# A change to a kernel

A Trainium2 kernel in raw Bass. Each change is traced through the code before it is run; then its result is given, and at the end why.

## The inputs

From the reference program:

~~~python
kernel_name = 'mk_hybrid_d1_jaxref_r4_de6e15'
~~~

The reference program's inputs, by name, type and shape:

~~~text
L0_attn_a_x: float32 [8, 512, 256]
L0_attn_a_ln1_g: float32 [256]
L0_attn_a_ln1_b: float32 [256]
L0_attn_a_ln2_g: float32 [256]
L0_attn_a_ln2_b: float32 [256]
L0_attn_a_rms_w: float32 [256]
L0_attn_a_in_proj_w: float32 [256, 512]
L0_attn_a_conv_w: float32 [256, 4]
L0_attn_a_conv_b: float32 [256]
L0_attn_a_x_proj_w: float32 [256, 96]
L0_attn_a_dt_proj_w: float32 [64, 256]
L0_attn_a_dt_proj_b: float32 [256]
L0_attn_a_A_log: float32 [256, 16]
L0_attn_a_D_param: float32 [256]
L0_attn_a_out_proj_w: float32 [256, 256]
L0_attn_a_ffn_w1: float32 [256, 1024]
L0_attn_a_ffn_b1: float32 [1024]
L0_attn_a_ffn_w2: float32 [1024, 256]
L0_attn_a_ffn_b2: float32 [256]
L0_attn_b_w_att_val: float32 [16, 16, 16]
L0_attn_b_wv_w: float32 [256, 256]
L0_attn_b_wv_b: float32 [256]
L0_attn_b_out_w: float32 [256, 256]
L0_attn_b_out_b: float32 [256]
L0_ffn_wf: float32 [256, 256]
L0_ffn_uf: float32 [256, 256]
L0_ffn_bf: float32 [256]
L0_ffn_wi: float32 [256, 256]
L0_ffn_ui: float32 [256, 256]
L0_ffn_bi: float32 [256]
L0_ffn_wc: float32 [256, 256]
L0_ffn_uc: float32 [256, 256]
L0_ffn_bc: float32 [256]
L0_ffn_wo: float32 [256, 256]
L0_ffn_uo: float32 [256, 256]
L0_ffn_bo: float32 [256]
L0_ffn_in_c: float32 [256]
~~~

## The kernel

This version passes the check below. Parts that the changes do not touch are left out, as marked.

~~~python
import numpy as np
import concourse.bass as bass
from concourse import mybir
from contextlib import ExitStack
F32 = mybir.dt.float32
BF16 = mybir.dt.bfloat16
ALU = mybir.AluOpType
ACT = mybir.ActivationFunctionType
AXIS = mybir.AxisListType
P = 128
D = 256
NB, L = 8, 512
# ... lines 13 to 38 left out
NU = 2 * NB
# ... lines 40 to 46 left out
def first_uses():
# ... lines 48 to 52 left out
    for i in range(-2, NB + 2):
        mid, front, back, gate = (0 <= i + d < NB for d in (1, 2, -1, -2))
        if mid:
            use("act", "xi", i + 1, 2)
        if back:
# ... lines 58 to 62 left out
        if mid:
            use("act", "z", i + 1, 2)
        if back:
            use("act", "bturn", i - 1, 2)
        if mid:
            use("act", "xp", i + 1, 1)
        if back:
            use("act", "ffn", i - 1, 4)
        if mid:
            use("act", "dt", i + 1, 2)
        if back:
# ... lines 74 to 76 left out
        if back:
            use("dve", "ffn_out", i - 1, 2)
        if gate:
            use("dve", "gf", i - 2, 2)
        if front:
            use("act", "fturn", i + 2, 2)
    return place, who
def second_uses():
# ... lines 85 to 88 left out
    for p in range(-4, NU):
        b, odd = p // 2, p % 2
        end, front, gate = 0 <= p - 1 < NU, odd and b + 2 < NB, 0 <= b - 1 < NB
# ... lines 92 to 96 left out
        if front:
# ... lines 98 to 101 left out
        if front:
            use(("q", b + 2, 0), "act")
            use(("q", b + 2, 1), "act")
        if odd and gate:
            for name in ("gc", "gf"):
# ... lines 107 to 127 left out
    use(("gf", last, 1), "act")
# ... lines 129 to 131 left out
def build(nc, t_in, out):
    ctx = ExitStack()
    with ctx:
        sem = lambda name: ctx.enter_context(nc.semaphore(name))
# ... lines 136 to 164 left out
        c_state = sb("c_state", NF, L)
# ... lines 166 to 181 left out
        K0, K1 = (sb1(f"back{i}", NT * D) for i in range(2))
# ... lines 183 to 197 left out
        T0, T1 = (sb1(f"front{i}", NT * D) for i in range(2))
# ... lines 199 to 245 left out
        r_pe, r_act, r_dve = sem("r_pe"), sem("r_act"), sem("r_dve")
        b_var, b_rstd, h2_ok, xs_ok, n_var, n_rstd, xr_ok, gth_ok, c_new = (sem(n) for n in (
            "b_var", "b_rstd", "h2_ok", "xs_ok", "n_var", "n_rstd", "xr_ok", "gth_ok", "c_new"))
# ... lines 249 to 262 left out
        def ring_done(e, *name):
            e.wait_ge(r_pe, PLACE1[name] + 1)
# ... lines 265 to 284 left out
        def sp_first(e):
# ... lines 286 to 320 left out
            for i in range(-2, NB + 2):
                s, mid, front, back, gate = (0 <= i + d < NB for d in (0, 1, 2, -1, -2))
# ... lines 323 to 326 left out
                if back:
# ... lines 328 to 338 left out
                if mid:
# ... lines 340 to 351 left out
                if mid:
# ... lines 353 to 359 left out
                if front:
# ... lines 361 to 370 left out
                if mid:
# ... lines 372 to 374 left out
                if back:
                    ring_out(e, "ffn_out", i - 1, 1)
                    e.dma_start(rows_of(x1_dram[i - 1]), x_back).then_inc(x1_sent[(i - 1) % 2], 16)
        def dve_first(e, own):
# ... lines 379 to 409 left out
                e.tensor_scalar(bg_neg[which].unsqueeze(2), bg_mv[which][:, :, 0:1], -1.0, None, ALU.mult)
                e.tensor_scalar(bg_rs[which].unsqueeze(2), bg_mv[which][:, :, 1:2], EPS, None, ALU.add).then_inc(var, 1)
            def conv(b, f):
                w = lambda k: conv_half[:, f * TAPS + k:f * TAPS + k + 1]
                cv = feat(mid0)[:, f, :]
                ring_out(e, "xi", b, f)
                if b > 0 and f == 0:
                    e.wait_ge(d_ok, b)
                own.up(e.tensor_scalar(cv, xi_pad[:, f, TAPS - 1:], w(TAPS - 1), conv_half[:, 8 + f:9 + f], ALU.mult, ALU.add))
                for k in range(TAPS - 1):
                    e.wait_ge(own.sem, own.n)
                    ins = e.scalar_tensor_tensor(cv, xi_pad[:, f, k:k + L], w(k), cv, ALU.mult, ALU.add)
                    if k < TAPS - 2:
                        own.up(ins)
                ins.then_inc(conv_ok, 1)
            def mid_xc(b):
                e.wait_ge(tanh_ok, 2 * b + 1)
                e.wait_ge(conv_ok, 2 * b + 2)
                if b >= 2:
                    ring_done(e, "out", b - 2, 1)
                    e.wait_ge(du_ok, b - 1)
                e.scalar_tensor_tensor(xc[b % 2], dd_out[:, :, 0, :], 1.0, feat(mid0), ALU.add, ALU.mult).then_inc(xc_ok, 1)
            def mid_sz(b):
                e.wait_ge(tanh_ok, 2 * b + 2)
                e.scalar_tensor_tensor(sz[b % 2], dd_out[:, :, 1, :], 1.0, sz[b % 2], ALU.add, ALU.mult).then_inc(sz_ok, 1)
            def mid_soft(b):
                ln, w_ = dd_out[:, :, 0, :], dd_out[:, :, 1, :]
                e.wait_ge(soft_ok, b + 1)
                own.up(e.scalar_tensor_tensor(w_, w_, 1.0, feat(mid0), ALU.subtract, ALU.subtract))
                own.up(e.tensor_tensor(ln, ln, feat(mid1), ALU.add))
                e.wait_ge(own.sem, own.n)
                e.tensor_tensor(ln, ln, w_, ALU.subtract).then_inc(d_ok, 1)
            def scan(b, u):
                f, q, jj = UNITS[u]
                n = NUNIT * b + u
                h, a = hb[n % NHB], dA[n % 2]
                to = h if u in POOL_HC else a
                e.wait_ge(bx_ok, n + 1)
                for g in range(2):
                    e.wait_ge(dA_ok, 2 * n + g + 1)
                    e.tensor_tensor_scan(to[:, g, :], a[:, g, :], h[:, g, :], 0.0, ALU.mult, ALU.add).then_inc(scan_ok, 1)
                if u not in POOL_HC:
                    e.wait_ge(scan_ok, 2 * n + 2)
                    e.tensor_tensor(h, a, bcb[q][:, 1, :, :], ALU.mult).then_inc(hc_dve, 1)
            def gated(b, f):
                x = xc[b % 2][:, f, :]
                e.wait_ge(sum_pe, 4 * b + 2 * f + 2)
                e.wait_ge(du_ok, b + 1)
                own.up(e.scalar_tensor_tensor(bank(4), x, col("D", f), bank(4), ALU.mult, ALU.add))
                e.wait_ge(own.sem, own.n)
                e.wait_ge(sz_ok, b + 1)
                e.tensor_tensor(x, bank(4), sz[b % 2][:, f, :], ALU.mult).then_inc(yT_ok, 1)
            def back_sum(b):
                e.wait_ge(xh_back_in, 16 * (b + 1))
                for u in range(2):
                    tiles = slice(2 * u, 2 * u + 2)
                    ring_done(e, "out", b, u)
                    e.tensor_tensor(xh_back[:, tiles, :], halves(ring("out", b, u)), xh_back[:, tiles, :], ALU.add).then_inc(r_dve, 1)
            def back_moments(b):
                ring_out(e, "out", b, 1)
                if b > 0:
                    e.wait_ge(h2_ok, b)
                norm_moments(xh_back, 0, b_var)
            def back_new(b):
                e.wait_ge(xs_ok, b + 1)
                for u in range(2):
                    tiles = slice(2 * u, 2 * u + 2)
                    ring_done(e, "ffn_out", b, u)
                    e.tensor_tensor(x_back[:, tiles, :], halves(ring("ffn_out", b, u)), x_back[:, tiles, :], ALU.add).then_inc(r_dve, 1)
                ring_out(e, "ffn_out", b, 1)
                if b > 0:
                    e.wait_ge(xr_ok, b)
                norm_moments(x_back, 1, n_var)
            def gate_in(b):
                ring_out(e, "gi", b, 1)
                for f in range(NF):
                    e.wait_ge(gth_ok, 4 * b + f + 1)
                    e.scalar_tensor_tensor(feat(X1)[:, f, :], feat(X1)[:, f, :], 1.0, ring("gc", b, f), ALU.add, ALU.mult).then_inc(r_dve, 1)
            def gate_state(b):
                if b == 0:
# ... lines 490 to 497 stand in the diff
            for i in range(-2, NB + 2):
                s, mid, front, back, gate = (0 <= i + d < NB for d in (0, 1, 2, -1, -2))
                for u in range(NUNIT):
                    if s:
# ... lines 502 to 513 stand in the diff
                        mid_sz(i + 1)
                    if u == 6 and front:
                        front_moments(i + 2)
                    if u == 10 and mid:
                        mid_soft(i + 1)
                    if u == 11 and s:
                        gated(i, 0)
                    if u == 11 and gate:
                        gate_in(i - 2)
                    if u == 12 and front:
                        front_square(i + 2)
                    if u == 14 and back:
                        back_new(i - 1)
                    if u == 15 and gate:
                        gate_state(i - 2)
                if i == -1:
                    e.wait_ge(w_gate, 64)
                    e.tensor_scalar(uh, uh, 0.5, None, ALU.mult).then_inc(set_gate, 1)
                    e.tensor_scalar(uo, uo, 0.5, None, ALU.mult).then_inc(set_gate, 1)
        def act_first(e, own):
            e.wait_ge(w_small, 64)
            c2 = VEC["A_log"][0]
            e.activation(A_neg, vec[:, c2:c2 + NJ * SG], ACT.Exp).then_inc(exp_A, 1)
            e.wait_ge(set_A, 1)
            e.wait_ge(set_bias, 2)
            e.wait_ge(set_pool, 2)
            def front_apply(b):
                e.wait_ge(f_rstd, 2 * b + 1)
                if b > 0:
                    ring_done(e, "fturn", b - 1, 1)
# ... lines 544 to 549 stand in the diff
            def front_square(b):
                e.wait_ge(h_ok, b + 1)
                for t in range(NT):
                    ins = e.activation(tok(T1)[:, t, :], tok(T0)[:, t, :], ACT.Square, accum_out=f_sq[:, t:t + 1])
                ins.then_inc(sq_ok, 1)
            def front_rms(b):
                e.wait_ge(f_rstd, 2 * b + 2)
                e.wait_ge(xh_ok, b + 1)
                for t in range(NT):
                    ins = e.activation(tok(T0)[:, t, :], tok(T0)[:, t, :], ACT.Copy, scale=f_sq[:, t:t + 1])
                ins.then_inc(m_ok, 1)
            def front_turned(b):
                for f in range(NF):
                    ring_done(e, "fturn", b, f)
                    e.activation(feat(T1)[:, f, :], ring("fturn", b, f), ACT.Copy, scale=col("rms_w", f)).then_inc(r_act, 1)
            def mid_xi(b):
                for f in range(NF):
                    ring_done(e, "xi", b, f)
                    if b > 0:
                        e.wait_ge(conv_ok, 2 * (b - 1) + f + 1)
                    e.activation(xi_pad[:, f, TAPS - 1:], ring("xi", b, f), ACT.Copy).then_inc(r_act, 1)
            def mid_z(b):
                for f in range(NF):
                    ring_done(e, "z", b, f)
                    if b >= 2:
                        e.wait_ge(yT_ok, 2 * (b - 2) + 2)
                    e.activation(sz[b % 2][:, f, :], ring("z", b, f), ACT.Copy, scale=0.5).then_inc(r_act, 1)
            def mid_th(b):
                e.wait_ge(conv_ok, 2 * b + 2)
                if b > 0:
                    e.wait_ge(dd_sent, 16 * b)
                e.activation(dd_out[:, :, 0, :], feat(mid0), ACT.Tanh).then_inc(tanh_ok, 1)
            def mid_tz(b):
                ring_out(e, "z", b, 1)
                e.activation(dd_out[:, :, 1, :], sz[b % 2], ACT.Tanh).then_inc(tanh_ok, 1)
            def mid_dbc(b):
                ring_done(e, "xp", b, 0)
                if b > 0:
                    e.wait_ge(bc_sent[(b - 1) % 2], 16 * ((b - 1) // 2 + 1))
                e.activation(dbc[0:NR, :], ring("xp", b, 0)[0:NR, :], ACT.Copy).then_inc(r_act, 1)
            def mid_dt(b):
                for f in range(NF):
                    ring_done(e, "dt", b, f)
                    e.activation(feat(mid0)[:, f, :], ring("dt", b, f), ACT.Abs, bias=col("dt_b", f))
                    e.activation(feat(mid1)[:, f, :], ring("dt", b, f), ACT.Relu, bias=col("dt_b", f)).then_inc(r_act, 1)
            def mid_soft(b):
                ring_out(e, "dt", b, 1)
                own.up(e.activation(mid0, mid0, ACT.Exp, scale=-1.0))
                e.wait_ge(own.sem, own.n)
                e.wait_ge(sz_ok, b + 1)
                own.up(e.activation(dd_out[:, :, 1, :], feat(mid0), ACT.Identity, bias=1.0))
                e.wait_ge(own.sem, own.n)
                e.wait_ge(xc_ok, b + 1)
                e.activation(dd_out[:, :, 0, :], dd_out[:, :, 1, :], ACT.Ln).then_inc(soft_ok, 1)
            def decay(b, u):
                f, q, jj = UNITS[u]
                n, k = NUNIT * b + u, NJ * b + 4 * f + jj
                e.wait_ge(dd_in[k % NSLOT], 16 * (k // NSLOT + 1))
                if n >= 2:
                    if (n - 2) % NUNIT in POOL_HC:
                        e.wait_ge(scan_ok, 2 * (n - 2) + 2)
                    else:
                        e.wait_ge(hc_dve, dve_hc(n - 2))
                for g in range(2):
                    a = (4 * f + jj) * SG + 2 * q + g
                    e.activation(dA[n % 2][:, g, :], ddb[k % NSLOT][:, 0, :], ACT.Exp, scale=A_neg[:, a:a + 1]).then_inc(dA_ok, 1)
            def apply(src, dst, which, done):
                for t in range(NT):
                    ins = e.activation(dst[:, t, :], src[:, t, :], ACT.Identity, scale=bg_rs[which][:, t:t + 1], bias=bg_nb[which][:, t:t + 1])
                ins.then_inc(done, 1)
            def back_apply(b):
                e.wait_ge(b_rstd, b + 1)
                if b > 0:
                    ring_done(e, "ffn_out", b - 1, 1)
                apply(xh_back, tok(K0), 0, h2_ok)
            def back_turned(b):
                for f in range(NF):
                    ring_done(e, "bturn", b, f)
                    e.activation(feat(K1)[:, f, :], ring("bturn", b, f), ACT.Identity, scale=col("ln2_g", f),
                                 bias=col("ln2_b", f)).then_inc(r_act, 1)
            def back_relu(b, c):
                name, k = ffn(c)
                ring_done(e, name, b, k)
                if c == 6 and b > 0:
                    e.wait_ge(xwo1_sent[(b - 1) % 2], 16 * ((b - 1) // 2 + 1))
                e.activation(relu[c], ring(name, b, k), ACT.Relu, bias=col("ffn_b1", c)).then_inc(r_act, 1)
            def gate_apply(b):
                e.wait_ge(n_rstd, b + 1)
                apply(x_back, tok(G0), 1, xr_ok)
            def gate_turned(b):
                for f in range(NF):
                    ring_done(e, "gturn", b, f)
                    e.activation(feat(X0)[:, f, :], ring("gturn", b, f), ACT.Copy).then_inc(r_act, 1)
            def gate_xwo(b):
                for u in range(2):
                    ring_done(e, "xwo", b, u)
                    e.activation(tok(G2)[:, 2 * u:2 * u + 2, :], halves(ring("xwo", b, u)), ACT.Copy).then_inc(r_act, 1)
            def gate_i(b):
                for f in range(NF):
                    ring_done(e, "gi", b, f)
                    e.activation(feat(X1)[:, f, :], ring("gi", b, f), ACT.Tanh, bias=half_bias[:, 2 + f:3 + f], scale=0.5).then_inc(r_act, 1)
            def gate_c(b):
                for f in range(NF):
                    ring_done(e, "gc", b, f)
                    e.activation(ring("gc", b, f), ring("gc", b, f), ACT.Tanh, bias=col("bc", f), scale=1.0).then_inc(gth_ok, 1)
            def gate_f(b):
                for f in range(NF):
                    ring_done(e, "gf", b, f)
                    e.activation(ring("gf", b, f), ring("gf", b, f), ACT.Tanh, bias=half_bias[:, f:f + 1], scale=0.5).then_inc(gth_ok, 1)
            for i in range(-2, NB + 2):
                s, mid, front, back, gate = (0 <= i + d < NB for d in (0, 1, 2, -1, -2))
                if s:
                    decay(i, 0)
                for u in range(NUNIT):
                    if s and u + 1 < NUNIT:
                        decay(i, u + 1)
                    if u == 0 and gate:
                        gate_apply(i - 2)
                    if u == 0 and mid:
# ... lines 669 to 682 stand in the diff
                    if u == 6 and back:
                        back_turned(i - 1)
                    if u == 6 and mid:
                        mid_dbc(i + 1)
                    if u == 7 and back:
                        for c in range(4):
                            back_relu(i - 1, c)
                    if u == 8 and mid:
                        mid_dt(i + 1)
                    if u == 8 and back:
                        back_relu(i - 1, 4)
# ... lines 694 to 704 stand in the diff
                        front_square(i + 2)
                    if u == 13 and front:
                        front_rms(i + 2)
                    if u == 15 and gate:
                        gate_f(i - 2)
                    if u == 15 and front:
                        front_turned(i + 2)
        def pool_first(e, own):
            e.memset(neg_half, -0.5).then_inc(set_pool, 1)
            e.memset(xi_pad[:, :, 0:TAPS - 1], 0.0).then_inc(set_pool, 1)
            e.memset(c_state, 0.0).then_inc(c_init, 1)
            e.wait_ge(w_small, 64)
            e.wait_ge(set_bias, 2)
            e.wait_ge(set_pool, 1)
            for f in range(NF):
                e.wait_ge(c_init, 1)
                e.tensor_scalar(c_state[:, f, :], c_state[:, f, :], in_c2[:, f:f + 1], None, ALU.add).then_inc(c_init, 1)
            def front_power(b):
                e.wait_ge(f_var, 2 * b + 1)
                own.up(e.tensor_tensor(f_rs, f_rs, neg_half.rearrange("p (a t) -> p a t", a=2), ALU.pow))
                e.wait_ge(own.sem, own.n)
                e.tensor_tensor(f_nb, f_neg.unsqueeze(1).to_broadcast([P, 2, NT]), f_rs, ALU.mult).then_inc(f_rstd, 1)
            def front_rms(b):
                e.wait_ge(f_var, 2 * b + 2)
                e.tensor_tensor(f_sq, f_sq, neg_half[:, 0:NT], ALU.pow).then_inc(f_rstd, 1)
            def norm_power(which, var, n, done):
                e.wait_ge(var, n)
                own.up(e.tensor_tensor(bg_rs[which], bg_rs[which], neg_half[:, 0:NT], ALU.pow))
                e.wait_ge(own.sem, own.n)
                e.tensor_tensor(bg_nb[which], bg_neg[which], bg_rs[which], ALU.mult).then_inc(done, 1)
            def front_scale(b):
                e.wait_ge(h_raw, b + 1)
# ... lines 737 to 742 stand in the diff
            def mid_du(b):
                e.wait_ge(d_ok, b + 1)
                e.wait_ge(xc_ok, b + 1)
                e.tensor_tensor(dd_out[:, :, 1, :], dd_out[:, :, 0, :], xc[b % 2], ALU.mult).then_inc(du_ok, 1)
            def bx(b, u):
                f, q, jj = UNITS[u]
                n, k = NUNIT * b + u, NJ * b + 4 * f + jj
                e.wait_ge(dd_in[k % NSLOT], 16 * (k // NSLOT + 1))
                e.wait_ge(bc_in[q], 32 * (b + 1))
                if n >= NHB:
                    e.wait_ge(sum_pe, (n - NHB) // 4 + 1)
                e.tensor_tensor(hb[n % NHB], ddb[k % NSLOT][:, 1:2, :].to_broadcast([P, 2, L]), bcb[q][:, 0, :, :],
                                ALU.mult).then_inc(bx_ok, 1)
            def hC(b, u):
                f, q, jj = UNITS[u]
                n = NUNIT * b + u
                e.wait_ge(scan_ok, 2 * n + 2)
                e.tensor_tensor(hb[n % NHB], hb[n % NHB], bcb[q][:, 1, :, :], ALU.mult).then_inc(hc_pool, 1)
            def back_residual(b):
                e.wait_ge(x_back_in, 16 * (b + 1))
                own.up(e.tensor_tensor(x_back, x_back, over_tiles(row("ffn_b2")), ALU.add))
                e.wait_ge(own.sem, own.n)
                ring_out(e, "out", b, 1)
                e.tensor_tensor(x_back, x_back, xh_back, ALU.add).then_inc(xs_ok, 1)
            AHEAD = 3
            for i in range(-2, NB + 2):
                s, mid, front, back, gate = (0 <= i + d < NB for d in (0, 1, 2, -1, -2))
                if s:
# ... lines 771 to 780 stand in the diff
                        back_residual(i - 1)
                    if u == 6 and mid:
                        e.wait_ge(sz_ok, i + 2)
                    if u == 6 and front:
                        front_power(i + 2)
                    if s and u in POOL_HC:
                        hC(i, u)
                    if u == 10 and mid:
                        mid_du(i + 1)
                    if u == 9 and front:
# ... lines 791 to 796 stand in the diff
                        bx(i, u + AHEAD)
        def pe_first(e):
            e.wait_ge(w_small, 64)
            def turn(src, f, to):
                for t in range(NT):
                    ins = e.transpose(to[:, t * P:(t + 1) * P], src[:, t, f * P:(f + 1) * P], ident)
                return ins
            def product(to, terms):
                for k, (l, r) in enumerate(terms):
                    ins = e.matmul(to, l, r, start=k == 0, stop=k == len(terms) - 1)
                return ins
            def token_product(to, u, lhsT, rhs):
                for t in (2 * u, 2 * u + 1):
                    ins = product(halves(to)[:, t % 2, :], [(lhsT[:, k, t * P:(t + 1) * P], rhs[:, k, :]) for k in range(NF)])
                return ins
            def turned(name, b, src):
                for f in range(NF):
                    ring_free(e, name, b, f)
                    turn(tok(src), f, ring(name, b, f)).then_inc(r_pe, 1)
            def front(b):
                e.wait_ge(m_ok, b + 1)
                turned("fturn", b, T0)
            def mid_in(b, name, part):
                if b == 0:
                    e.wait_ge(w_mamba, 64)
                ring_out(e, "fturn", b, 1)
                for f in range(NF):
                    ring_free(e, name, b, f)
                    w = slice(part * D + f * P, part * D + (f + 1) * P)
                    product(ring(name, b, f), [(w_in[:, k, w], feat(T1)[:, k, :]) for k in range(NF)]).then_inc(r_pe, 1)
            def mid_xp(b):
                e.wait_ge(xc_ok, b + 1)
                ring_free(e, "xp", b, 0)
                product(ring("xp", b, 0)[0:NR, :], [(w_xp[:, k, :], xc[b % 2][:, k, :]) for k in range(NF)]).then_inc(r_pe, 1)
            def mid_dt(b):
                ring_out(e, "xp", b, 0)
                for f in range(NF):
                    ring_free(e, "dt", b, f)
                    product(ring("dt", b, f), [(w_dt[0:RANK, f * P:(f + 1) * P], dbc[0:RANK, :])]).then_inc(r_pe, 1)
            def sums(b, group):
                f, q = group // 2, group % 2
                hc_done(e, b, group)
                if q == 0 and 2 * b + f > 0:
                    e.wait_ge(yT_ok, 2 * b + f)
                for g in range(2):
                    for jj in range(4):
                        h = hb[(NUNIT * b + 4 * group + jj) % NHB]
                        ins = e.matmul(bank(4)[jj * EB:(jj + 1) * EB, :], sel, h[:, g, :], start=(q == 0 and g == 0),
                                       stop=(q == 1 and g == 1))
                ins.then_inc(sum_pe, 1)
            def back_out(b):
                e.wait_ge(yT_ok, 2 * b + 2)
                for u in range(2):
                    ring_free(e, "out", b, u)
                    token_product(ring("out", b, u), u, xc[b % 2], w_out).then_inc(r_pe, 1)
            def back_turn(b):
                e.wait_ge(h2_ok, b + 1)
                turned("bturn", b, K0)
            def back_first(b, c):
                name, k = ffn(c)
                if b == 0 and c == 0:
                    e.wait_ge(w_ffn, 32)
                if c == 0:
                    ring_out(e, "bturn", b, 1)
                ring_free(e, name, b, k)
                product(ring(name, b, k), [(w1[:, j, c * P:(c + 1) * P], feat(K1)[:, j, :]) for j in range(NF)]).then_inc(r_pe, 1)
            def back_second(b, u):
                ring_out(e, "ffn4", b, 3)
                ring_free(e, "ffn_out", b, u)
                for t in (2 * u, 2 * u + 1):
                    ins = product(halves(ring("ffn_out", b, u))[:, t % 2, :],
                                  [(relu[c][:, t * P:(t + 1) * P], w2[:, c, :]) for c in range(HID // P)])
                ins.then_inc(r_pe, 1)
            def gate_turn(b):
                e.wait_ge(xr_ok, b + 1)
                turned("gturn", b, G0)
            def gate_xwo(b):
                if b == 0:
                    e.wait_ge(w_gate, 64)
                ring_out(e, "gturn", b, 1)
                for u in range(2):
                    ring_free(e, "xwo", b, u)
                    token_product(ring("xwo", b, u), u, feat(X0), wo).then_inc(r_pe, 1)
# ... lines 880 to 890 left out
            for i in range(-2, NB + 2):
                s, mid, front_, back, gate = (0 <= i + d < NB for d in (0, 1, 2, -1, -2))
                if back:
                    sums(i - 1, 3)
                if mid:
                    mid_in(i + 1, "xi", 0)
                if back:
                    back_out(i - 1)
                if gate:
                    gate_turn(i - 2)
                    gate_xwo(i - 2)
                    gate_one(i - 2, "gi", 1)
                if mid:
                    mid_in(i + 1, "z", 1)
                if back:
                    back_turn(i - 1)
                if mid:
# ... lines 908 to 910 left out
                if back:
                    for c in range(4):
                        back_first(i - 1, c)
                if mid:
                    mid_dt(i + 1)
                if back:
# ... lines 917 to 922 left out
                if back:
# ... lines 924 to 926 left out
                if back:
                    back_second(i - 1, 1)
                if gate:
                    gate_one(i - 2, "gf", 0)
                if front_:
                    front(i + 2)
# ... lines 933 to 1038 left out
        def dve_second(e, own):
# ... lines 1040 to 1168 left out
            def gate_keep(b, f):
                misc_out(e, ("gf", b, f))
# ... lines 1171 to 1175 left out
            def gate_state(b, f):
                misc_done(e, ("gf", b, 1))
# ... lines 1178 to 1180 left out
            for p in range(-4, NU):
                b, odd = p // 2, p % 2
                end, front, gate, out_, val = 0 <= p - 1 < NU, b + 2 < NB, 0 <= b - 1 < NB, 0 <= b - 1 < NB, 0 <= b + 1 < NB
                for s in range(NSC):
                    if scores_at(p, s):
                        top(p, s)
                    if s in (0, 1) and odd and front:
# ... lines 1188 to 1219 left out
                    if s in (25, 26) and not odd and front:
# ... lines 1221 to 1223 left out
                    if s == 27 and not odd and front:
# ... lines 1225 to 1250 left out
            for f in range(NF):
                if f == 0:
                    e.wait_ge(last_act, 5)
                else:
                    misc_out(e, ("gf", last, 1))
# ... lines 1256 to 1284 left out
        def act_second(e, own):
# ... lines 1286 to 1330 left out
            def gate_xwo(b, k):
                if b > 0:
                    e.wait_ge(xwo2_sent[(b - 1) % 2], 16 * ((b - 1) // 2 + 1))
                misc_done(e, ("xwo", b, k))
                e.activation(tok(H2)[:, 2 * k:2 * k + 2, :], halves(misc(("xwo", b, k))), ACT.Copy).then_inc(m2_act, 1)
            def gate_act(b, f, name, dst, scale, bias):
                misc_done(e, (name, b, f))
                if name == "gf":
# ... lines 1339 to 1343 left out
            for p in range(-4, NU):
                b, odd = p // 2, p % 2
                end, front, gate = 0 <= p - 1 < NU, b + 2 < NB, 0 <= b - 1 < NB
                split = odd and front and b + 2 > 0
                for s in range(NSC):
# ... lines 1349 to 1354 left out
                    if s in (8, 9) and odd and front:
# ... lines 1356 to 1360 left out
                    if s in (13, 14) and odd and front:
# ... lines 1362 to 1368 left out
                    if s == 19 and not odd and front:
# ... lines 1370 to 1376 left out
                    if s in (27, 29) and not odd and gate:
                        gate_xwo(b - 1, (s - 27) // 2)
                    if s in (26, 30) and odd and gate:
                        gate_act(b - 1, (s - 26) // 4, "gf", H3, 0.5, bias_f)
# ... lines 1381 to 1384 left out
            for n, (dst, scale, bias) in enumerate([(H0, 0.5, bias_i), (H3, 1.0, bias_c), (H3, 0.5, bias_f)]):
                for f in range(NF):
# ... lines 1387 to 1391 left out
                    else:
                        misc_done(e, ("gf", last, 1))
                        e.activation(feat(dst)[:, f, :], misc(("gf", last, 1)), ACT.Tanh, bias=bias(f), scale=scale).then_inc(m2_act, 1)
# ... lines 1395 to 1398 left out
        def pool_second(e, own):
# ... lines 1400 to 1447 left out
            for p in range(-4, NU):
                b, odd = p // 2, p % 2
                front, gate = b + 2 < NB, not odd and 0 <= b - 1 < NB
                if not odd and front and b + 2 > 0:
# ... lines 1452 to 1454 left out
                if not odd and front:
# ... lines 1456 to 1458 left out
                if odd and front:
# ... lines 1460 to 1471 left out
        def pe_second(e):
# ... lines 1473 to 1562 left out
            def gate_xwo(b, t):
                if t == 0:
                    misc_out(e, ("gturn", b, 1))
                token_tile("xwo", b, t, feat(H1), wo)
# ... lines 1567 to 1578 left out
            for p in range(-4, NU):
                b, odd = p // 2, p % 2
                end, front, gate = 0 <= p - 1 < NU, odd and b + 2 < NB, 0 <= b - 1 < NB
                for s in range(NSC):
# ... lines 1583 to 1598 left out
                    if s in (7, 8) and front:
# ... lines 1600 to 1602 left out
                    if s in (11, 12) and front:
# ... lines 1604 to 1614 left out
                    if 22 <= s < 26 and odd and gate:
                        gate_term(b - 1, "gf", 0, 0, s - 22)
                    if 25 <= s < 29 and not odd and gate:
                        gate_xwo(b - 1, s - 25)
                    if 26 <= s < 30 and odd and gate:
                        gate_term(b - 1, "gf", 0, 1, s - 26)
# ... lines 1621 to 1630 left out
            def gate_bank(n):
                f, g = n % 2, (1, 2, 0)[n // 2]
                to = bank(LAST_BANKS[n]) if n < 5 else misc(("gf", last, 1))
# ... lines 1634 to 1647 left out
            misc_free(e, ("gf", last, 1))
# ... lines 1649 to 1720 left out
~~~

## The check

Each version is built for the chip and then run in the instruction-level simulator with its race detector on. The run must end, and the outputs must be finite and agree with the reference within bounds. A version can fail by a data race, a semaphore race, a deadlock, NaN or inf, wrong values, a read of memory that it has not written, or a refusal by the build. The simulator fills memory that was never written with NaN and refuses most reads of bytes that still belong to an earlier tile. The race detector takes semaphore waits and drains, with what follows from them, as order. Queue order serves between TensorE's matmuls and transposes, except in the row-tile case below; on another engine it does not order a compute instruction's write after an earlier compute instruction's read, whatever the distance. It also counts as data races, when nothing orders them, two engines on one PSUM bank and 32-partition quadrant, reads included; two matmuls from different row tiles of one tiling mode into one bank and quadrant; and two Pool instructions in which different Q7 cores both read or both write the same 16 partitions, the cores being counted from each operand's start partition. A wait on an engine's compute instruction covers its earlier compute instructions. Most reads of SBUF or PSUM bytes last written under another tensor's name are refused, padding included.

## Change 1, to the kernel above

~~~diff
--- before.py
+++ after.py
@@ -490,8 +490,9 @@
                     e.wait_ge(c_init, 1 + NF)
                 else:
                     e.wait_ge(c_new, b)
+                ring_done(e, "gf", b, 1)
                 for f in range(NF):
-                    e.wait_ge(gth_ok, 4 * b + 4)
+                    e.wait_ge(gth_ok, 4 * b + 3 + f)
                     e.scalar_tensor_tensor(c_state[:, f, :], ring("gf", b, f), 1.0, c_state[:, f, :], ALU.add, ALU.mult).then_inc(r_dve, 1)
                 ring_out(e, "gf", b, 1)
                 e.scalar_tensor_tensor(c_state, c_state, 0.5, feat(X1), ALU.mult, ALU.add).then_inc(c_new, 1)
@@ -502,12 +503,12 @@
                         scan(i, u)
                     if u == 0 and back:
                         gated(i - 1, 1)
+                    if u == 1 and back:
+                        back_sum(i - 1)
                     if u == 2 and back:
-                        back_sum(i - 1)
+                        back_moments(i - 1)
                     if u in (1, 2) and mid:
                         conv(i + 1, u - 1)
-                    if u == 3 and back:
-                        back_moments(i - 1)
                     if u == 4 and mid:
                         mid_xc(i + 1)
                     if u == 6 and mid:
@@ -544,6 +545,7 @@
                 for t in range(NT):
                     ins = e.activation(tok(T0)[:, t, :], x_front[:, t, :], ACT.Identity, scale=f_rs[:, 1, t:t + 1], bias=f_nb[:, 1, t:t + 1])
                 ins.then_inc(h_raw, 1)
+            def front_norm(b):
                 for t in range(NT):
                     ins = e.activation(x_front[:, t, :], x_front[:, t, :], ACT.Identity, scale=f_rs[:, 0, t:t + 1], bias=f_nb[:, 0, t:t + 1])
                 ins.then_inc(xn_ok, 1)
@@ -669,14 +671,14 @@
                         mid_xi(i + 1)
                     if u == 2 and gate:
                         gate_turned(i - 2)
-                    if u == 2 and mid:
+                    if u == 2 and gate:
+                        gate_xwo(i - 2)
+                    if u == 3 and mid:
                         mid_th(i + 1)
-                    if u == 3 and gate:
-                        gate_xwo(i - 2)
+                    if u == 3 and back:
+                        back_apply(i - 1)
                     if u == 4 and gate:
                         gate_i(i - 2)
-                    if u == 4 and back:
-                        back_apply(i - 1)
                     if u == 5 and mid:
                         mid_z(i + 1)
                         mid_tz(i + 1)
@@ -694,11 +696,13 @@
                         back_relu(i - 1, 5)
                     if u == 8 and front:
                         front_apply(i + 2)
-                    if u == 9 and mid:
-                        mid_soft(i + 1)
                     if u == 9 and back:
                         back_relu(i - 1, 6)
                         back_relu(i - 1, 7)
+                    if u == 9 and mid:
+                        mid_soft(i + 1)
+                    if u == 10 and front:
+                        front_norm(i + 2)
                     if u == 11 and gate:
                         gate_c(i - 2)
                     if u == 11 and front:
@@ -737,6 +741,7 @@
                 own.up(e.tensor_tensor(tok(T0), tok(T0), over_tiles(row("ln1_g")), ALU.mult))
                 e.wait_ge(own.sem, own.n)
                 e.tensor_tensor(tok(T0), tok(T0), over_tiles(row("ln1_b")), ALU.add).then_inc(h_ok, 1)
+            def front_sum(b):
                 e.wait_ge(h_ok, b + 1)
                 e.wait_ge(xn_ok, b + 1)
                 e.tensor_tensor(x_front, x_front, tok(T0), ALU.add).then_inc(xh_ok, 1)
@@ -771,10 +776,10 @@
                     for u in range(AHEAD):
                         bx(i, u)
                 for u in range(NUNIT):
+                    if u == 2 and back:
+                        norm_power(0, b_var, i, b_rstd)
                     if u in (1, 2) and mid:
                         e.wait_ge(conv_ok, 2 * (i + 1) + u)
-                    if u == 3 and back:
-                        norm_power(0, b_var, i, b_rstd)
                     if u == 4 and mid:
                         e.wait_ge(xc_ok, i + 2)
                     if u == 4 and back:
@@ -791,6 +796,7 @@
                         front_scale(i + 2)
                     if u == 12 and front:
                         front_rms(i + 2)
+                        front_sum(i + 2)
                     if u == 14 and back:
                         norm_power(1, n_var, i, n_rstd)
                     if s and u + AHEAD < NUNIT:
~~~

### Trace

1. The hunks in order:
 - DVE `gate_state`: adds `ring_done(e, "gf", b, 1)`, and the `gth_ok` wait becomes `4*b+3+f`. Touches the gf ring banks and `c_state`.
 - DVE loop: `back_sum` moves from u=2 to u=1, ahead of `conv(.,0)`. `back_moments` moves from u=3 to u=2, ahead of `conv(.,1)`. Touches `r_dve`, `b_var`, `xh_back`.
 - ACT `front_apply` is split: the in-place `x_front` pass with `xn_ok` becomes `front_norm`.
 - ACT loop: `gate_xwo` goes u=3 to 2, `mid_th` u=2 to 3, `back_apply` u=4 to 3.
 - ACT loop: `mid_soft` goes after relu 6 and 7 at u=9, and `front_norm` is at u=10.
 - Pool `front_scale` is split: the sum into `x_front` (`xh_ok`) becomes `front_sum`.
 - Pool loop: `norm_power(0,...)` goes u=3 to 2, ahead of the conv wait.
 - Pool loop: `front_sum` runs at u=12 after `front_rms`.

2. `gate_state` counts. `gth_ok` has one producer, ACT: `gate_c` adds 2 and `gate_f` adds 2 per b. For b=0, gc gives 1 and 2, gf gives 3 and 4. The DVE waits are 3 (f=0) and 4 (f=1). For b=7 they are 31 and 32, again exactly the increment of gf f. Each in-place Tanh is finished before DVE reads its bank.

3. Can DVE on gf 0 meet ACT or PE on gf 1 in one bank? They are two successive uses in the ring (`use` with count 2), and gf 0 is not freed until the DVE read raises `r_dve`. Two uses live together cannot share a bank, because `ring_free` for the second would then wait on the first's consumer, which now waits on `ring_done` of the second. The old code would have stopped too: it waited for both gf tanhs before reading either. So the banks differ. `ring_done` needs PE to write gf 1, whose slot was freed by uses consumed earlier (gc at u=11, ffn_out at u=14). It ends.

4. RAW into the final op: `ring_out(e, "gf", b, 1)` still waits for the second `r_dve` increment, which covers both `c_state` halves and the earlier `gate_in` writes of X1. Closed.

5. `r_dve` order. The visible dve uses are out, (gc), ffn_out, gf. DVE still runs `back_sum` u=1, `gate_in` u=11, `back_new` u=14, `gate_state` u=15. `conv` raises `conv_ok`, not `r_dve`. The order is unchanged.

6. Does `back_sum` at u=1 stall? It waits for PE out(i-1), which needs `yT_ok` 2b+2. The last increment of that is `gated(i-1,1)` at DVE u=0, earlier in the queue. PE's xi product comes first and needs fturn of the previous iteration. Nothing there needs `conv(i+1,0)`. For i=1: `yT_ok>=2`, `gated(0,0)` at i=0 u=11 and `gated(0,1)` at i=1 u=0 make 2. It also needs `xh_back_in`, whose load lies in left-out lines.

7. `back_moments` at u=2 has `ring_out(out,b,1)` for the sum and `h2_ok>=b` for the old readers of the statistics. Pool `norm_power` at u=2 waits `b_var>=i`. To supply it DVE needs scans 0 to 2. Their `bx` are issued by Pool before the u loop, and ACT issues decay 0 to 2 by its u=1. Pool's u=1 `conv_ok` wait is met by DVE u=1. The later Pool wait for conv second half comes after `norm_power`, matching DVE's new order. No cycle.

8. ACT ring order. `r_act` raisers now run xi, gturn, xwo (u=2), gi (u=4), z (5), bturn, xp (6), ffn (7), dt (8), the remaining relus, and fturn (15). `mid_th`, `back_apply`, `mid_soft` and `front_norm` do not raise `r_act`, so moving them past these leaves the count order as before.

9. ACT `gate_xwo` at u=2 waits for PE xwo. PE may need the out banks drained, by DVE `back_sum` at u=1, which of ACT's decays needs only dA 0 and 1. ACT has issued decay up to 3. Good. G2 overwrite: the relu 6 wait on `xwo1_sent` suggests shared memory. `ring_done(xwo)` follows PE's earlier `back_second` of the previous iteration, since PE matmuls complete in program order by the Trainium skill's TensorE page. Closed.

10. `mid_th` at u=3 produces the tanh that DVE takes in `mid_xc` at u=4. Its own waits are `conv_ok` 2b+2 (DVE u=2) and `dd_sent`. ACT at u=3 has already issued decay 4, so DVE can reach u=4. `back_apply` at u=3 waits `b_rstd`, supplied by Pool u=2. K0's old readers are covered by `ring_done(ffn_out,b-1,1)`, behind PE's bturn and ffn matmuls of b-1. K0 is its own `back0` buffer; whether a gate name also uses it is in left-out lines, and no printed line shows an overlap.

11. u=9 reorder: relu 6 and 7 wait PE and, for relu 6, `xwo1_sent`. PE's ffn products need K1 and freed banks (ACT u=7 and 8), not `mid_soft`. DVE's `mid_soft` at u=10 then waits `soft_ok`, still raised by ACT at u=9; its decay 10 is already issued. The place of the xwo send is left out.

12. `front_norm`: is `x_front` still unaltered? ACT reads it into T0, later rewrites it in place, and `xn_ok` follows. Pool's `front_scale` up to `h_ok` touches T0 only. The write-after-read between the two ACT loops is not guarded by a printed wait when i=-2; the relation is between the same two loops, previously adjacent. Queue order alone would not serve by the check's wording. The previous version had these same two loops with no wait between them and passed, so this pair is accepted there; the change adds `mid_soft`'s own-semaphore waits between them for i>=-1 and removes none. No new exposure.

13. `f_rs`/`f_nb` are now read until u=10. The next writer of `f_rs` is DVE `front_moments` of the next block, which must have its `x_front` loaded (`f_nb` is next written by Pool `front_power`, behind `f_var`); a load over `x_front` follows the store of the sum, thus `xh_ok`, thus `xn_ok`. The load's own waits are left out, but `xh_ok` is the only signal for the stored result. Consistent.

14. `front_sum` at Pool u=12 waits `h_ok` and `xn_ok` (ACT u=10). T0 is rescaled by ACT `front_rms` at u=13, which waits `xh_ok>=b+1`, so the sum reads the unscaled T0. ACT `front_square` meanwhile only reads T0. Chain: `h_ok` (Pool 9), Square (ACT), DVE `front_square` u=12, Pool `front_rms` u=12, `front_sum`, ACT u=13. Pool has issued bx through 14 before u=12, so DVE reaches u=12. Acyclic.

15. `xh_ok` now comes later, so SP waits longer at its front part. After it are printed a mid part and the x1 send (DVE u=14). If a DMA needed for u<=12 of the same iteration stood behind that wait, it would hang. Those lines are left out and none printed shows it.

16. Weighing: no fault is found. The riskiest new access is `front_sum` reading T0 late against ACT's in-place rescale, closed by `e.wait_ge(xh_ok, b + 1)` in ACT `front_rms`. What remains is SP's unseen order. The forecast is a pass.

Verdict before the run: it passes the check (chance of passing: 86 in 100).

### Result

The version passed the check. It also gave the right result on a Trainium2 chip.

## Why change 1 passed

A near version failed with a data race:

~~~text
RaceCondition: Single-core race (core 0)
WRITE(c_state) without proper synchronization with prior op READ(c_state) which is PE instruction #335, but this WRITE is only synchronized with PE instructions through #332.
Prior Instruction I-10005 :  PE Matmult out=[dt.float32@psum_set+3072:[[4096, 128], [1, 512]]] in=[dt.float32@c_state_set:[[1024, 128], [1, 512]], dt.float32@uh_set+128:[[1536, 128], [1, 128]]] start_tensor_calc=False stop_tensor_calc=False tile_size=(128, 128) tile_position=(0, 0) 
[cut]
~~~

From that version to this one:

~~~diff
--- before.py
+++ after.py
@@ -491,4 +491,5 @@
                 else:
                     e.wait_ge(c_new, b)
+                ring_done(e, "gf", b, 1)
                 for f in range(NF):
                     e.wait_ge(gth_ok, 4 * b + 3 + f)
~~~

The place most likely to break was DVE `gate_state`. In the near version its first loop pass waits only for `gth_ok` 4b+3, ACT's tanh of gf 0, and then overwrites `c_state[:, 0, :]`. PE reads `c_state` as a matmul operand with `uh`; the message names that matmul as instruction #335 and says the write was ordered only through PE #332.

The old wait, 4b+4, covered this indirectly: ACT's tanh of gf 1 follows `ring_done(e, "gf", b, 1)`, so PE's gf 1 product, and every earlier PE instruction, had finished. With 4b+3 alone, only PE's work through gf 0 is known to be done, while gf 1 may still be reading the half being overwritten. That the named matmul belongs to the gf 1 product is likely; the body of `gate_one` is not printed.

The added `ring_done(e, "gf", b, 1)` waits on `r_pe` for gf 1's own increment before the first write, and a wait on an engine's compute instruction covers its earlier compute instructions (the check's rule). The near version differs by that one line, and it fails with this race. The split of the tanh wait is then harmless, since each pass needs only its own bank's tanh: 4b+3 for f=0, 4b+4 for f=1.

The trace in hindsight. The forecast was right, but the deciding hazard was missed. Steps 2 to 4 treat the gf banks, the tanh counts and the last operation; none asks who still reads `c_state` when f=0 overwrites it. Step 3 uses `ring_done` only to argue that the banks differ and to ask whether the wait ends. Step 16 names "The riskiest new access is `front_sum`"; the near run shows the `c_state` write was the place that breaks. Step 12 closed on the previous version passing with the two loops adjacent. Of the `front` iterations, i=-2 to 5, `mid_soft`'s own-semaphore waits stand between the loops for i=-1 to 5, and no printed wait does at i=-2; the pass settles that doubt. Steps 6, 10, 11, 13 and 15 rested partly on left-out lines; the pass settles them.

To carry over. When a wait on one engine's result is loosened before an in-place write, list every engine that reads the written buffer, and check that the weaker count, or an added wait, still covers the last reader.
